# A change to a kernel

A Trainium2 kernel in raw Bass. Each change is traced through the code before it is run; then its result is given, and at the end why.

## The inputs

From the reference program:

~~~python
kernel_name = 'mk_decoder_preln_d1_seqx_r4_022de9'
~~~

The reference program's inputs, by name, type and shape:

~~~text
x: float32 [4, 512, 1024]
ctx_4096: float32 [4, 64, 1024]
mask_SxS2_bk0: bool [512, 64]
L0_attn_ln_w: float32 [1024]
L0_attn_ln_b: float32 [1024]
L0_attn_Wq: float32 [1024, 1024]
L0_attn_Wk: float32 [256, 1024]
L0_attn_Wv: float32 [256, 1024]
L0_attn_Wo: float32 [1024, 1024]
L0_xattn_w_q: float32 [1024, 1024]
L0_xattn_w_k: float32 [256, 1024]
L0_xattn_w_v: float32 [256, 1024]
L0_xattn_w_out: float32 [1024, 1024]
L0_ffn_route_w: float32 [8, 1024]
L0_ffn_A: float32 [8, 16, 1024]
L0_ffn_Bw: float32 [8, 1024, 16]
~~~

## The kernel

This version passes the check below. Parts that the changes do not touch are left out, as marked.

~~~python
from contextlib import ExitStack
import concourse.bass as bass
from concourse import mybir
F32 = mybir.dt.float32
F16 = mybir.dt.float16
BF16 = mybir.dt.bfloat16
I32 = mybir.dt.int32
U8 = mybir.dt.uint8
ACT = mybir.ActivationFunctionType
ALU = mybir.AluOpType
AX = mybir.AxisListType
P = 128
B, S, D = 4, 512, 1024
C = 64
H, G, DH = 32, 8, 32
R = H // G
E, LR = 8, 16
NT = S // P
KC = D // P
KV = G * DH
NQKV = D + 2 * KV
NR = G + H
EPS = 1e-5
QB = 127.0
MAGIC = 1.5 * 2.0**23
SHRINK = 1.0 / 64
MASKED = -3.3895313892515355e38
RSQRT_SEED = float(0x5F3759DF)
T_USES = NT + 4 * G + NT
MX_USES = NT * H + 2 * NT
S_USES = 3 * NT + NT * H
S_RING = 3
T_RING = 1
S_COUNT = [len(range(s, S_USES, S_RING)) for s in range(S_RING)]
POOL_CHUNKS = 3
class Chain:
    def __init__(self, eng, sem, base=0):
        self.eng, self.sem, self.base, self.n = eng, sem, base, 0
    def link(self, ins):
        self.n += 1
        ins.then_inc(self.sem, 1)
        self.eng.wait_ge(self.sem, self.base + self.n)
def bc(ap, axis, n):
    a = ap.unsqueeze(axis)
    shape = list(a.shape)
    shape[axis] = n
    return a.broadcast_to(shape)
def rsqrt(eng, ch, out, v, tmp, iters=3):
    ch.link(eng.tensor_scalar(out.bitcast(I32), v.bitcast(I32), -0.5, RSQRT_SEED, ALU.mult, ALU.add))
    for _ in range(iters):
        ch.link(eng.tensor_tensor(tmp, out, out, ALU.mult))
        ch.link(eng.tensor_tensor(tmp, tmp, v, ALU.mult))
        ch.link(eng.tensor_scalar(tmp, tmp, -0.5, 1.5, ALU.mult, ALU.add))
        ch.link(eng.tensor_tensor(out, out, tmp, ALU.mult))
PIECE = 8192
PIECES_K = KV * D // 16 // PIECE
PIECES_O = D * D // 16 // PIECE
def tile_stats(eng, ch, mean_var, parts, tile, held):
    eng.bn_stats(parts[:, 0:6], tile[:, 0:S])
    ch.link(eng.bn_stats(parts[:, 6:12], tile[:, S:D]))
    eng.memset(held, 0.0)
    ch.link(eng.bn_aggr(mean_var, parts))
STEPS = NT * H
PER_G = NT * R
EARLY = PER_G + 6
STACK_AT = {2: 0, 4: 1, 6: 2}
MAX_AT = 11
SPLIT_AT = MAX_AT - 1
DVE_LINKS_A = 95
LOTS = (("keys", KV, 0), ("values", KV, D + KV), ("queries", D, KV), ("output", D, None))
def round_weights(nc, wqT, wkT, wvT, woT, wk_lanes, wo_lanes, Wt, Wo, wm, cst):
    ctx = ExitStack()
    with ctx:
        def sb(name, shape, dt):
            return ctx.enter_context(nc.sbuf_tensor("w_" + name, shape, dt))
        def sem(name):
            return ctx.enter_context(nc.semaphore("w_" + name))
        raw = [sb(f"raw_{name}", [P, KC, width], F32) for name, width, _ in LOTS]
        lanes = sb("lanes", [P, 2, 1 + PIECE], F32)
        ones = sb("ones", [P, P], F32)
        magic = sb("magic", [P, 1], F32)
        wsum = sb("wsum", [P, 4], F32)
        wr = sb("wr", [P, 4], F32)
        psW = [ctx.enter_context(nc.psum_tensor(f"psW{n}", [P, 1], F32)) for n in range(4)]
        lanes_in = [sem(f"lanes_in{i}") for i in range(2)]
        lanes_clear = sem("lanes_clear")
        piece_summed = sem("piece_summed")
        raw_in = [sem(f"raw_in{n}") for n in range(4)]
        fixed = sem("fixed")
        summed = sem("summed")
        totalled = sem("totalled")
        scaled = sem("scaled")
        rounded = sem("rounded")
        dve_links = sem("dve_links")
        block = ctx.enter_context(nc.Block())
        @block.sync
        def _(sp):
            for n, src in enumerate((wkT, wvT, wqT, woT)):
                sp.dma_start(raw[n][:], src.rearrange("(k p) n -> p k n", p=P)).then_inc(raw_in[n], 16)
        @block.gpsimd
        def _(pool):
            pool.wait_ge(lanes_clear, 1)
            for i in range(PIECES_K + PIECES_O):
                src, j = (wk_lanes, i) if i < PIECES_K else (wo_lanes, i - PIECES_K)
                if i >= 2:
                    pool.wait_ge(piece_summed, i - 1)
                pool.dma_start(lanes[0:P:8, i % 2, 1:], src[:, j * PIECE:(j + 1) * PIECE]).then_inc(lanes_in[i % 2], 16)
        @block.tensor
        def _(pe):
            pe.wait_ge(fixed, 2)
            for n in range(4):
                if n == 0:
                    pe.wait_ge(piece_summed, PIECES_K)
                elif n < 3:
                    pe.wait_ge(summed, n)
                else:
                    pe.wait_ge(piece_summed, PIECES_K + PIECES_O)
                pe.matmul(psW[n][:], ones[:], wsum[:, n:n + 1], start=True, stop=True).then_inc(totalled, 1)
        @block.scalar
        def _(act):
            for n in range(4):
                if n == 3:
                    for i in range(PIECES_K, PIECES_K + PIECES_O):
                        last = i == PIECES_K + PIECES_O - 1
                        act.wait_ge(lanes_in[i % 2], 16 * (i // 2 + 1))
                        act.wait_ge(piece_summed, i)
                        src = lanes[:, i % 2, 1 if i == PIECES_K else 0:]
                        act.activation(src, src, ACT.Abs,
                                       accum_out=wsum[:, 3:4] if last else lanes[:, (i + 1) % 2, 0:1]).then_inc(piece_summed, 1)
                act.wait_ge(scaled, n + 1)
                for k in range(KC):
                    act.activation(raw[n][:, k, :], raw[n][:, k, :], ACT.Identity, scale=wr[:, n:n + 1],
                                   bias=magic[:]).then_inc(rounded, 1)
        @block.vector
        def _(dve):
            ch = Chain(dve, dve_links)
            dve.memset(ones[:], 1.0).then_inc(fixed, 1)
            dve.memset(magic[:], MAGIC).then_inc(fixed, 1)
            dve.memset(lanes[:], 0.0).then_inc(lanes_clear, 1)
            def limit(n):
                _, width, col = LOTS[n]
                for k in range(KC):
                    w = raw[n][:, k, :]
                    dve.wait_ge(rounded, KC * n + k + 1)
                    ch.link(dve.tensor_scalar(w, w, MAGIC + 1, MAGIC - 1, ALU.min, ALU.max))
                    dve.tensor_scalar(Wo[:, k, :] if col is None else Wt[:, k, col:col + width], w, MAGIC, None,
                                      ALU.subtract)
            for n, (name, width, _) in enumerate(LOTS):
                dve.wait_ge(raw_in[n], 16)
                if n == 0:
                    dve.wait_ge(lanes_clear, 1)
                    for i in range(PIECES_K):
                        last = i == PIECES_K - 1
                        dve.wait_ge(lanes_in[i % 2], 16 * (i // 2 + 1))
                        if i > 0:
                            dve.wait_ge(piece_summed, i)
                        dve.tensor_reduce(wsum[:, 0:1] if last else lanes[:, (i + 1) % 2, 0:1],
                                          lanes[:, i % 2, 1 if i == 0 else 0:], AX.X, ALU.add,
                                          apply_absolute_value=True).then_inc(piece_summed, 1)
                elif n < 3:
                    dve.tensor_reduce(wsum[:, n:n + 1], raw[n][:].rearrange("p k n -> p (k n)"), AX.X, ALU.add,
                                      apply_absolute_value=True).then_inc(summed, 1)
                if n > 0:
                    limit(n - 1)
                dve.wait_ge(totalled, n + 1)
                ch.link(dve.tensor_scalar(wm[:, n:n + 1], psW[n][:], 1.0 / (D * width), EPS, ALU.mult, ALU.max))
                dve.reciprocal(wr[:, n:n + 1], wm[:, n:n + 1]).then_inc(scaled, 1)
            limit(3)
            ch.link(dve.tensor_scalar(cst[:, 0:1], wm[:, 0:1], wm[:, 2:3], DH**-0.5 / SHRINK**2, ALU.mult, ALU.mult))
            ch.link(dve.tensor_scalar(cst[:, 1:2], wm[:, 1:2], 1.0 / SHRINK, None, ALU.mult))
            ch.link(dve.tensor_scalar(cst[:, 2:3], cst[:, 1:2], QB, None, ALU.mult))
            ch.link(dve.tensor_scalar(cst[:, 3:4], wm[:, 3:4], 1.0 / QB, None, ALU.mult))
def phase_a(nc, x, ln_w, ln_b, cos, sin, ident, x1, Wt, Wo, cst):
    ctx = ExitStack()
    with ctx:
        def sb(name, shape, dt):
            return ctx.enter_context(nc.sbuf_tensor("a_" + name, shape, dt))
        def pb(name, shape, dt=F32):
            return ctx.enter_context(nc.psum_tensor("a_" + name, shape, dt))
        def sem(name):
            return ctx.enter_context(nc.semaphore("a_" + name))
        lnw = sb("lnw", [P, D], F32)
        lnb = sb("lnb", [P, D], F32)
        cs = sb("cs", [P, NT, DH], F32)
        sn = sb("sn", [P, NT, DH], F32)
        id32 = sb("id32", [P, P], F32)
        id16 = sb("id16", [P, P], F16)
        magic = sb("magic", [P, 1], F32)
        xt = sb("xt", [P, NT, D], F32)
        y = sb("y", [P, 2, D], F32)
        qi = sb("qi", [P, 2, D], F16)
        aT = sb("aT", [P, KC, S], F16)
        oT = sb("oT", [P, 2, KC, P], F16)
        qs = sb("qs", [P, 2, NQKV], F32)
        rot = sb("rot", [P, NR * DH], F32)
        rot2 = sb("rot2", [P, NR * DH], F32)
        heads = sb("heads", [P, NT, NR, 3 * DH], F16)
        st = sb("st", [P, 3, 1 + R, S], F16)
        Vs = sb("Vs", [P, NT, G, 2 * DH + 1], F16)
        att = sb("att", [P, NT, D], F32)
        pt = sb("pt", [P, 2, NT, S], F32)
        lo = sb("lo", [P, 2, NT, S], F16)
        bn = sb("bn", [P, NT, 12], F32)
        mv = sb("mv", [P, NT, 2], F32)
        va = sb("va", [P, NT], F32)
        held = sb("held", [P, 1 + NT], F32)
# ... lines 207 to 225 left out
        O = [bank[:, 0:NT * (DH + 1)].rearrange("p (t c) -> p t c", t=NT) for bank in psO]
# ... lines 227 to 265 left out
        def t_act(t):
            return t_place["act", t]
        def t_stack(g, n):
            return t_place["stack", g, n]
        def t_max(g):
            return t_place["max", g]
        def t_out(t):
            return t_place["out", t]
        def s_proj(t, n):
            return 3 * t + n
        def s_score(step):
            return 3 * NT + step
        @block.sync
        def _(sp):
            sp.dma_start(id32[:], ident).then_inc(ident_in, 16)
            sp.dma_start(cs[:], cos.rearrange("(t p) d -> p t d", p=P)).then_inc(consts, 16)
            sp.dma_start(sn[:], sin.rearrange("(t p) d -> p t d", p=P)).then_inc(consts, 16)
            sp.dma_start(lnw[:], ln_w.partition_broadcast(P)).then_inc(consts, 16)
            sp.dma_start(lnb[:], ln_b.partition_broadcast(P)).then_inc(consts, 16)
            with sp.Fori(0, B) as b:
                for t in range(NT):
                    sp.wait_ge(x1_out[t], 16 * b + 16)
                    sp.dma_start(xt[:, t, :], x[bass.ds(b, 1), t * P:(t + 1) * P, :].rearrange("o p n -> (o p) n")).then_inc(x_in[t], 16)
                for g in range(G):
                    sp.wait_ge(t_free, T_RING + b * T_USES + t_max(g) + 1)
                    for r in range(R):
                        sp.dma_start(st[96:98, g % 3, 1 + r, :], ms[2 * r:2 * r + 2, g % 2, :]).then_inc(max_row[g % 2], 16)
                for t in range(NT):
                    sp.wait_ge(x1_ready, b * NT + t + 1)
                    sp.dma_start(x1[bass.ds(b, 1), t * P:(t + 1) * P, :].rearrange("o p n -> (o p) n"), xt[:, t, :]).then_inc(x1_out[t], 16)
            for t in range(NT):
                sp.wait_ge(x1_out[t], 16 * B + 16)
        @block.tensor
        def _(pe):
            pe.wait_ge(ident_cast, 1)
            with pe.Fori(0, B) as b:
                def t_bank(use):
                    pe.wait_ge(t_free, b * T_USES + use + 1)
                    return psT[use % T_RING]
                def m_bank(use):
                    pe.wait_ge(m_free, b * MX_USES + use + 1)
                    return psM[use % 2]
                def s_bank(use):
                    s = use % S_RING
                    pe.wait_ge(s_free[s], b * S_COUNT[s] + use // S_RING + 1)
                    return psS[s]
                def transpose_act(t):
                    pe.wait_ge(q_int, b * NT + t + 1)
                    bank = t_bank(t_act(t))
                    for k in range(KC):
                        mm = pe.transpose(bank[:, k * P:(k + 1) * P], qi[:, t % 2, k * P:(k + 1) * P], id16[:])
                    mm.then_inc(t_full, 1)
                def project(t):
                    pe.wait_ge(t_free, b * T_USES + T_RING + t_act(t) + 1)
                    for n in range(3):
                        bank = s_bank(s_proj(t, n))
                        for k in range(KC):
                            mm = pe.matmul(bank[:], aT[:, k, t * P:(t + 1) * P], Wt[:, k, n * S:(n + 1) * S],
                                           start=(k == 0), stop=(k == KC - 1))
                        mm.then_inc(s_full[s_proj(t, n) % S_RING], 1)
                def stack(g, n):
                    if g == 0 and n == 0:
                        pe.wait_ge(heads_hi, b * 2 * NT + 2 * NT)
                        pe.wait_ge(heads_lo, b * 3 * NT + 3 * NT)
                    bank = t_bank(t_stack(g, n))
                    lot = ([g, G + R * g], [G + R * g + 1, G + R * g + 2], [G + R * g + 3])[n]
                    for i, h in enumerate(lot):
                        for t in range(NT):
                            mm = pe.transpose(bank[0:96, i * S + t * P:i * S + (t + 1) * P], heads[:, t, h, :], id16[:])
                    mm.then_inc(t_full, 1)
                def rows(w):
                    g, r, t = w // PER_G, w // NT % R, w % NT
                    pe.wait_ge(t_free, b * T_USES + T_RING + t_stack(g, (r + 1) // 2) + 1)
                    bank = m_bank(w)
                    pe.matmul(bank[:], st[0:96, g % 3, 1 + r, t * P:(t + 1) * P], st[0:96, g % 3, 0, :],
                              start=True, stop=True).then_inc(m_full, 1)
                def max_rows(g):
                    pe.wait_ge(max_ready, b * G + g + 1)
                    bank = t_bank(t_max(g))
                    for t in range(NT):
                        mm = pe.transpose(bank[0:2 * R, t * P:(t + 1) * P],
                                          nml[:, g % 2, t, :, :].rearrange("p r a -> p (r a)"), id16[:])
                    mm.then_inc(t_full, 1)
                def scores(step):
                    g, r, c = step // PER_G, step // NT % R, step % NT
                    if step % PER_G == 0:
                        pe.wait_ge(max_row[g % 2], b * 16 * R * (G // 2) + 16 * R * (g // 2 + 1))
                    use = s_score(step)
                    bank = s_bank(use)
                    pe.matmul(bank[:], st[0:98, g % 3, 0, c * P:(c + 1) * P], st[0:98, g % 3, 1 + r, :],
                              start=True, stop=True).then_inc(s_full[use % S_RING], 1)
                def weigh(h, t):
                    g = h // R
# ... lines 359 to 418 left out
                def t_take(use):
                    act.wait_ge(t_full, b * T_USES + use + 1)
                    return psT[use % T_RING]
                def s_take(use):
                    s = use % S_RING
                    act.wait_ge(s_full[s], b * S_COUNT[s] + use // S_RING + 1)
                    return psS[s], s_free[s]
                def normalise(t):
                    if t == 0:
                        act.wait_ge(ln_scale, b + 1)
                    if t >= 2:
                        act.wait_ge(q_int, b * NT + t - 1)
                    act.activation(y[:, t % 2, :], xt[:, t, :], ACT.Identity, scale=rs[:, t:t + 1],
                                   bias=va[:, t:t + 1]).then_inc(xhat, 1)
                def to_integers(t):
                    act.wait_ge(tok_scale, b * NT + t + 1)
                    act.activation(y[:, t % 2, :], y[:, t % 2, :], ACT.Identity, scale=sq[:, t:t + 1],
                                   bias=magic[:]).then_inc(q_magic, 1)
                def lay_act(t):
                    bank = t_take(t_act(t))
                    act.activation(aT[:, :, t * P:(t + 1) * P], bank[:].rearrange("p (k q) -> p k q", k=KC),
                                   ACT.Copy).then_inc(t_free, 1)
                def projected(t):
                    if t >= 2:
                        act.wait_ge(rot_cos, b * NT + t - 1)
                        act.wait_ge(heads_lo, b * 3 * NT + 3 * (t - 1))
                    for n in range(3):
                        bank, free = s_take(s_proj(t, n))
                        act.activation(qs[:, t % 2, n * S:(n + 1) * S], bank[:], ACT.Copy,
                                       scale=sx[:, t:t + 1]).then_inc(free, 1)
                def split_heads(t):
                    for n in range(3):
                        use = s_proj(t, n)
                        act.wait_ge(s_free[use % S_RING], b * S_COUNT[use % S_RING] + use // S_RING + 2)
                    act.activation(Vs[:, t, :, 0:DH], qs[:, t % 2, D + KV:NQKV].rearrange("p (g d) -> p g d", g=G),
                                   ACT.Copy).then_inc(v_hi, 1)
                    act.wait_ge(rot_done, b * NT + t + 1)
                    k_, q_ = rot[:, 0:KV].rearrange("p (h d) -> p h d", d=DH), rot[:, KV:].rearrange("p (h d) -> p h d", d=DH)
                    act.activation(heads[:, t, 0:G, 0:2 * DH].rearrange("p h (a d) -> p h a d", a=2),
                                   bc(k_, 2, 2), ACT.Copy).then_inc(heads_hi, 1)
                    act.activation(heads[:, t, G:NR, :].rearrange("p h (a d) -> p h a d", a=3)[:, :, 0:3:2, :],
                                   bc(q_, 2, 2), ACT.Copy).then_inc(heads_hi, 1)
                def lay_stack(g, n):
                    bank = t_take(t_stack(g, n))
                    first, num = ((0, 2), (2, 2), (4, 1))[n]
                    act.activation(st[0:96, g % 3, first:first + num, :].rearrange("p a q -> p (a q)"),
                                   bank[0:96, 0:num * S], ACT.Copy).then_inc(t_free, 1)
                def lay_max(g):
                    bank = t_take(t_max(g))
                    act.activation(ms[:, g % 2, :], bank[0:2 * R, 0:S], ACT.Copy).then_inc(t_free, 1)
                def exps(step):
                    h, c = divmod(step, NT)
                    if h >= 3 and c == 0:
                        act.wait_ge(pv_done, b * H + h - 2)
                    bank, free = s_take(s_score(step))
                    act.activation(pts[h % 3][:, c, :], bank[:], ACT.Exp, scale=cst[:, 0:1]).then_inc(free, 1)
# ... lines 475 to 508 left out
        @block.gpsimd
        def _(pool):
            with pool.Fori(0, B) as b:
                def scale_ln(t):
                    pool.wait_ge(xhat, b * NT + t + 1)
                    if t == 0:
                        pool.wait_ge(consts, 64)
                    pool.tensor_tensor(y[:, t % 2, :], y[:, t % 2, :], lnw[:], ALU.mult).then_inc(xw, 1)
                def rotate(t):
                    for n in range(3):
                        use = s_proj(t, n)
                        pool.wait_ge(s_free[use % S_RING], b * S_COUNT[use % S_RING] + use // S_RING + 2)
                    if t >= 1:
                        pool.wait_ge(heads_hi, b * 2 * NT + 2 * t)
                        pool.wait_ge(heads_lo, b * 3 * NT + 3 * t)
                    pool.tensor_tensor(rot[:].rearrange("p (h d) -> p h d", d=DH),
                                       qs[:, t % 2, 0:NR * DH].rearrange("p (h d) -> p h d", d=DH),
                                       bc(cs[:, t, :], 1, NR), ALU.mult).then_inc(rot_cos, 1)
                scale_ln(0)
                scale_ln(1)
                for t in range(NT):
                    if t + 2 < NT:
                        scale_ln(t + 2)
                    rotate(t)
                for h in range(H):
                    for c in range(POOL_CHUNKS):
                        use = s_score(NT * h + c)
                        pool.wait_ge(s_free[use % S_RING], b * S_COUNT[use % S_RING] + use // S_RING + 2)
                        ins = pool.tensor_tensor(los[h % 3][:, c, :], pts[h % 3][:, c, :], pt_hi[h % 3][:, c, :], ALU.subtract)
                    ins.then_inc(lo_pool, 1)
        @block.vector
        def _(dve):
# ... lines 541 to 552 left out
            with dve.Fori(0, B) as b:
                ch = Chain(dve, dve_links, b * DVE_LINKS_A)
                def m_take(use):
                    dve.wait_ge(m_full, b * MX_USES + use + 1)
                    return psM[use % 2]
                for t in range(NT):
                    dve.wait_ge(x_in[t], 16 * b + 16)
                    tile_stats(dve, ch, mv[:, t, :], bn[:, t, :], xt[:, t, :], held[:, 0:1])
                ch.link(dve.tensor_scalar(va[:], mv[:, :, 1], 1.0 + EPS, EPS * EPS, ALU.mult, ALU.add))
                rsqrt(dve, ch, rs[:], va[:], tmp[:])
                ch.link(dve.tensor_scalar(va[:], mv[:, :, 0], -1.0, None, ALU.mult))
                dve.tensor_tensor(va[:], va[:], rs[:], ALU.mult).then_inc(ln_scale, 1)
                def shift_ln(t):
                    dve.wait_ge(xw, b * NT + t + 1)
                    ch.link(dve.tensor_tensor(y[:, t % 2, :], y[:, t % 2, :], lnb[:], ALU.add))
                    ch.link(dve.tensor_reduce(am[:, t:t + 1], y[:, t % 2, :], AX.X, ALU.max, apply_absolute_value=True))
                    ch.link(dve.tensor_scalar(am[:, t:t + 1], am[:, t:t + 1], EPS, None, ALU.max))
                    ch.link(dve.tensor_scalar(sx[:, t:t + 1], am[:, t:t + 1], SHRINK / QB, None, ALU.mult))
                    ch.link(dve.reciprocal(sq[:, t:t + 1], am[:, t:t + 1]))
                    dve.tensor_scalar(sq[:, t:t + 1], sq[:, t:t + 1], QB, None, ALU.mult).then_inc(tok_scale, 1)
                def quantise(t):
                    dve.wait_ge(q_magic, b * NT + t + 1)
                    if t >= 2:
                        dve.wait_ge(t_full, b * T_USES + t_act(t - 2) + 1)
                    dve.tensor_scalar(qi[:, t % 2, :], y[:, t % 2, :], MAGIC, QB, ALU.subtract, ALU.min).then_inc(q_int, 1)
                def rotate(t):
                    for n in range(3):
                        use = s_proj(t, n)
                        dve.wait_ge(s_free[use % S_RING], b * S_COUNT[use % S_RING] + use // S_RING + 2)
                    src = qs[:, t % 2, 0:NR * DH].rearrange("p (h d) -> p h d", d=DH)
                    dst = rot2[:].rearrange("p (h d) -> p h d", d=DH)
                    hd = DH // 2
                    ch.link(dve.tensor_tensor(dst[:, :, 0:hd], src[:, :, hd:DH], bc(sn[:, t, 0:hd], 1, NR), ALU.mult))
                    ch.link(dve.tensor_tensor(dst[:, :, hd:DH], src[:, :, 0:hd], bc(sn[:, t, hd:DH], 1, NR), ALU.mult))
                    dve.wait_ge(rot_cos, b * NT + t + 1)
                    dve.tensor_tensor(rot[:], rot[:], rot2[:], ALU.add).then_inc(rot_done, 1)
                    dve.wait_ge(v_hi, b * NT + t + 1)
                    dve.tensor_tensor(Vs[:, t, :, DH + 1:], qs[:, t % 2, D + KV:NQKV].rearrange("p (g d) -> p g d", g=G),
# ... lines 591 to 598 left out
                def maxima(w):
                    g, r, t = w // PER_G, w // NT % R, w % NT
                    bank = m_take(w)
                    dve.tensor_reduce(nm[:, g % 2, t, r:r + 1], bank[:], AX.X, ALU.max, negate=True).then_inc(m_free, 1)
                def split_max(g):
                    dve.wait_ge(m_free, 2 + b * MX_USES + NT * R * (g + 1))
                    ch.link(dve.tensor_copy(nml[:, g % 2, :, :, 0], nm[:, g % 2, :, :]))
                    dve.tensor_tensor(nml[:, g % 2, :, :, 1], nm[:, g % 2, :, :], nml[:, g % 2, :, :, 0],
                                      ALU.subtract).then_inc(max_ready, 1)
                def low(h, c):
                    use = s_score(NT * h + c)
                    dve.wait_ge(s_free[use % S_RING], b * S_COUNT[use % S_RING] + use // S_RING + 2)
                    ins = dve.tensor_tensor(los[h % 3][:, c, :], pts[h % 3][:, c, :], pt_hi[h % 3][:, c, :], ALU.subtract)
                    if c == NT - 1:
                        ins.then_inc(lo_dve, 1)
                def divide(h):
                    dve.wait_ge(pv_done, b * H + h + 1)
                    ch.link(dve.reciprocal(rc[:, h % 2, :], O[h % 2][:, :, DH]))
                    dve.tensor_tensor(att[:, :, h * DH:(h + 1) * DH], O[h % 2][:, :, 0:DH], bc(rc[:, h % 2, :], 2, DH),
                                      ALU.mult).then_inc(o_free, 1)
# ... lines 619 to 630 left out
                for step in range(STEPS):
# ... lines 632 to 639 left out
                    if h >= 3 and c == 2:
                        divide(h - 3)
                for c in range(POOL_CHUNKS, NT):
                    low(H - 1, c)
                for h in range(H - 3, H):
                    divide(h)
                dve.wait_ge(o_free, 2 + (b + 1) * H)
                ch.link(dve.tensor_reduce(oam[:], att[:], AX.X, ALU.max, apply_absolute_value=True))
                ch.link(dve.tensor_scalar(oam[:], oam[:], cst[:, 1:2], EPS, ALU.mult, ALU.max))
                ch.link(dve.reciprocal(osq[:], oam[:]))
                ch.link(dve.tensor_scalar(osx[:], oam[:], cst[:, 3:4], None, ALU.mult))
                dve.tensor_scalar(osq[:], osq[:], cst[:, 2:3], None, ALU.mult).then_inc(o_scale, 1)
                for t in range(NT):
                    dve.wait_ge(o_magic, b * NT + t + 1)
                    dve.wait_ge(t_full, b * T_USES + (t_out(t - 2) if t >= 2 else t_act(NT - 2 + t)) + 1)
                    dve.tensor_scalar(qi[:, t % 2, :], y[:, t % 2, :], MAGIC, QB, ALU.subtract, ALU.min).then_inc(o_int, 1)
                for t in range(NT):
                    for n in range(2):
                        bank = m_take(NT * H + 2 * t + n)
                        half = xt[:, t, n * S:(n + 1) * S]
                        ins = dve.scalar_tensor_tensor(half, bank[:], osx[:, t:t + 1], half, ALU.mult, ALU.add)
                        ins.then_inc(m_free, 1)
                    dve.wait_ge(m_free, 2 + b * MX_USES + NT * H + 2 * t + 2)
                    dve.memset(tmp[:, t:t + 1], 0.0).then_inc(x1_ready, 1)
                assert ch.n == DVE_LINKS_A, ch.n
UP = 64.0
GP = G // 2
HC = KC // 2
NH = 2 * R
NE = E * LR
Q_USES = 2 + G + NT
W_USES = 4 * NT
X_USES = 2 * NT + GP * NT + 2 * NT + 2 * NT + NT
SPLITS = (("wq", KC * D), ("wout", KC * D), ("wk", KC * KV), ("wv", KC * KV), ("ra", KC * (NE + E)), ("bw", D))
DVE_LINKS_B = 102
def split_weights(nc, sources, parts):
    ctx = ExitStack()
    with ctx:
        raw = {n: ctx.enter_context(nc.sbuf_tensor("s_raw_" + n, [P, cols], F32)) for n, cols in SPLITS}
        raw_in = {n: ctx.enter_context(nc.semaphore("s_raw_in_" + n)) for n, _ in SPLITS}
        high = ctx.enter_context(nc.semaphore("s_high"))
        block = ctx.enter_context(nc.Block())
        @block.sync
        def _(sp):
            for n, cols in SPLITS:
                src = sources[n]
                k = src.shape[0] // P
                sp.dma_start(raw[n][:].rearrange("p (k n) -> p k n", k=k),
                             src.rearrange("(k p) n -> p k n", p=P)).then_inc(raw_in[n], 16)
        @block.scalar
        def _(act):
            for n, cols in SPLITS:
                act.wait_ge(raw_in[n], 16)
                act.activation(parts[n][0], raw[n][:], ACT.Copy, scale=UP).then_inc(high, 1)
        @block.vector
        def _(dve):
            for i, (n, cols) in enumerate(SPLITS):
                dve.wait_ge(high, i + 1)
                dve.scalar_tensor_tensor(parts[n][1], raw[n][:], UP, parts[n][0], ALU.mult, ALU.subtract)
def phase_b(nc, x1, ctxT, mask, ident, out, parts):
    ctx = ExitStack()
    with ctx:
        def sb(name, shape, dt):
            return ctx.enter_context(nc.sbuf_tensor("b_" + name, shape, dt))
        def pb(name, shape, dt=F32):
            return ctx.enter_context(nc.psum_tensor("b_" + name, shape, dt))
        def sem(name):
            return ctx.enter_context(nc.semaphore("b_" + name))
        def cols(name, k):
            return [p.rearrange("p (k n) -> p k n", k=k) for p in parts[name]]
        wq, wout, wk, wv, ra = (cols(n, KC) for n in ("wq", "wout", "wk", "wv", "ra"))
        bw = parts["bw"]
        def pair(name, shape):
            return [sb(name + "_hi", shape, F16), sb(name + "_lo", shape, F16)]
# ... lines 714 to 749 left out
        O = psV[:, 0:4 * 2 * (DH + 1)].rearrange("p (a h c) -> p a h c", a=4, h=2)
# ... lines 751 to 765 left out
        def x_ln(t, n):
            return 2 * t + n
        def x_p(u):
            return 2 * NT + u
        def x_att(t, n):
            return 2 * NT + GP * NT + 2 * t + n
        def x_ln3(t, n):
            return x_att(NT, 0) + 2 * t + n
        def x_wh(t):
            return x_ln3(NT, 0) + t
        def q_heads(g):
            return 2 + g
        def q_exp(t):
            return 2 + G + t
        def k_hi_count(b):
            return b * (4 + 2 + G)
        @block.sync
        def _(sp):
            sp.dma_start(idf[:], ident).then_inc(ident_in, 16)
            sp.dma_start(mk[:], mask.rearrange("(t p) c -> p t c", p=P)).then_inc(mask_in, 16)
            with sp.Fori(0, B) as b:
                for t in range(NT):
                    sp.wait_ge(x_out[t], 16 * b + 16)
                    sp.dma_start(xt[:, t, :], x1[bass.ds(b, 1), t * P:(t + 1) * P, :].rearrange("o p n -> (o p) n")).then_inc(x_in[t], 16)
                sp.wait_ge(ctx_lo, b + 1)
                sp.dma_start(cf[:], ctxT[bass.ds(b, 1), :, :].rearrange("o (k p) c -> p (o k) c", p=P)).then_inc(ctx_in, 16)
                for t in range(NT):
                    sp.wait_ge(out_ready, b * NT + t + 1)
                    sp.dma_start(out[bass.ds(b, 1), t * P:(t + 1) * P, :].rearrange("o p n -> (o p) n"), xt[:, t, :]).then_inc(x_out[t], 16)
            for t in range(NT):
                sp.wait_ge(x_out[t], 16 * B + 16)
        @block.tensor
        def _(pe):
            pe.wait_ge(ident_in, 16)
            pe.wait_ge(fixed, 6)
            with pe.Fori(0, B) as b:
                def x_bank(use):
                    pe.wait_ge(x_free, b * X_USES + use + 1)
                    return psX[use % 2]
                def q_bank(use):
                    pe.wait_ge(q_free, b * Q_USES + use + 1)
                    return psQ[use % 2]
                def products(bank, terms, first=True, last=True):
                    for i, (l, r) in enumerate(terms):
                        mm = pe.matmul(bank, l, r, start=(first and i == 0), stop=(last and i == len(terms) - 1))
                    return mm
                def three(l, r):
                    return [(l[0], r[0]), (l[0], r[1]), (l[1], r[0])]
                def at(pair_, *key):
                    return [p[key] for p in pair_]
                def transpose_z(t, use):
                    pe.wait_ge(z_ready, b * 2 * NT + (0 if use == x_ln else NT) + t + 1)
                    for n in range(2):
                        bank = x_bank(use(t, n))
                        for j in range(HC):
                            k = HC * n + j
                            mm = pe.transpose(bank[:, j * P:(j + 1) * P], z[:, t % 2, k * P:(k + 1) * P], idf[:])
                        mm.then_inc(x_full, 1)
# ... lines 824 to 837 left out
                def project_queries(g, half):
                    if g == 0 and half == 0:
                        pe.wait_ge(x_free, b * X_USES + 2 + 2 * NT)
                    bank = q_bank(q_heads(g)) if half == 0 else psQ[q_heads(g) % 2]
                    terms = []
                    for k in range(HC * half, HC * half + HC):
                        terms += three([p[:, k, g * P:(g + 1) * P] for p in wq], [c[:, k, :] for c in zT])
                    mm = products(bank[:], terms, first=(half == 0), last=(half == 1))
                    if half == 1:
                        mm.then_inc(q_full, 1)
                def scores(u):
                    gp, t = divmod(u, NT)
                    if t == 0:
                        pe.wait_ge(q_free, b * Q_USES + 2 + q_heads(2 * gp + 1) + 1)
                    pe.wait_ge(c_free, b * GP * NT + u + 1)
                    pe.matmul(psC[:], idb[:], bc(mb[:, t, :], 1, NH), start=True, stop=False)
                    for i in range(2):
                        g = 2 * gp + i
                        q = [p[:, g, t * P:(t + 1) * P] for p in qT]
                        mm = products(psC[:, R * i:R * i + R, :], three(q, [p[:, g] for p in kB]), first=False, last=(i == 1))
                    mm.then_inc(c_full, 1)
                def transpose_p(u):
                    pe.wait_ge(p_ready, b * GP * NT + u + 1)
                    bank = x_bank(x_p(u))
                    for j in range(4):
                        mm = pe.transpose(bank[:, j * P:(j + 1) * P],
                                          sc[:, u % 2, 2 * j:2 * j + 2, :].rearrange("p h c -> p (h c)"), idf[:])
                    mm.then_inc(x_full, 1)
                def weigh(u):
                    gp, t = divmod(u, NT)
                    pe.wait_ge(x_free, b * X_USES + 2 + x_p(u) + 1)
                    pe.wait_ge(v_free, b * GP * NT + u + 1)
                    for j in range(4):
                        g = 2 * gp + j // 2
                        mm = products(O[:, j, :, :], three([p[:, u % 2, j, :] for p in pT], [p[:, g] for p in vB]))
                    mm.then_inc(v_full, 1)
                def attend_out(t):
                    if t == 0:
                        pe.wait_ge(v_free, b * GP * NT + 1 + GP * NT)
                    for n in range(2):
                        bank = x_bank(x_att(t, n))
                        for j in range(HC):
                            k = HC * n + j
                            mm = pe.transpose(bank[:, j * P:(j + 1) * P], att[:, t, k * P:(k + 1) * P], idf[:])
                        mm.then_inc(x_full, 1)
                def w_bank(use):
                    pe.wait_ge(w_free, b * W_USES + use + 1)
                    return psW[use % 2]
                def project_out(t):
                    pe.wait_ge(x_free, b * X_USES + 2 + x_att(t, 1) + 1)
                    for n in range(2):
                        bank = w_bank(2 * t + n)
                        terms = []
                        for k in range(KC):
                            terms += three([c[:, k, t * P:(t + 1) * P] for c in oT], [p[:, k, n * S:(n + 1) * S] for p in wout])
                        products(bank[:], terms).then_inc(w_full, 1)
                def expert_rows(t):
                    pe.wait_ge(x_free, b * X_USES + 2 + x_ln3(t, 1) + 1)
                    bank = q_bank(q_exp(t))
                    terms = []
                    for k in range(KC):
                        terms += three([c[:, k, t * P:(t + 1) * P] for c in zT], [p[:, k, :] for p in ra])
                    products(bank[:, 0:NE + E], terms).then_inc(q_full, 1)
                def transpose_wh(t):
                    pe.wait_ge(wh_ready, b * NT + t + 1)
                    bank = x_bank(x_wh(t))
                    pe.transpose(bank[:, 0:P], wh[:].rearrange("p e r -> p (e r)"), idf[:]).then_inc(x_full, 1)
                def expert_out(t):
                    pe.wait_ge(x_free, b * X_USES + 2 + x_wh(t) + 1)
                    for n in range(2):
                        bank = w_bank(2 * NT + 2 * t + n)
                        products(bank[:], three([p[:, t % 2, :] for p in whT],
                                                [p[:, n * S:(n + 1) * S] for p in bw])).then_inc(w_full, 1)
# ... lines 911 to 941 left out
        def _(act):
            with act.Fori(0, B) as b:
                def high(use, dst, src_cols=None, view=None):
                    act.wait_ge(x_full, b * X_USES + use + 1)
                    bank = psX[use % 2]
                    src = bank[:] if src_cols is None else bank[:, 0:src_cols]
                    if view is not None:
                        src = src.rearrange("p (k q) -> p k q", k=view)
                    act.activation(dst, src, ACT.Copy).then_inc(x_hi, 1)
                def normalise(t, second):
                    act.wait_ge(ln_scale, 2 * b + (2 if second else 1))
                    if second or t >= 2:
                        last = (x_ln3(t - 2, 1) if t >= 2 else x_ln(t + 2, 1)) if second else x_ln(t - 2, 1)
                        act.wait_ge(x_full, b * X_USES + last + 1)
                    act.activation(z[:, t % 2, :], xt[:, t, :], ACT.Identity, scale=rs[:, t:t + 1],
                                   bias=va[:, t:t + 1]).then_inc(z_ready, 1)
                def lay_z(t, use):
                    for n in range(2):
                        high(use(t, n), zT[0][:, HC * n:HC * n + HC, t * P:(t + 1) * P], view=HC)
                def queries(g):
                    act.wait_ge(q_full, b * Q_USES + q_heads(g) + 1)
                    act.activation(qT[0][:, g, :], psQ[q_heads(g) % 2][:], ACT.Copy, scale=1.0 / UP).then_inc(q_hi, 1)
# ... lines 964 to 999 left out
                for t in range(2):
                    normalise(t, True)
                for t in range(NT):
                    lay_z(t, x_ln3)
                    if t + 2 < NT:
                        normalise(t + 2, True)
                for t in range(NT):
                    high(x_wh(t), whT[0][:, t % 2, :], src_cols=P)
        @block.vector
        def _(dve):
# ... lines 1010 to 1026 left out
            dve.wait_ge(mask_in, 16)
            dve.tensor_scalar(mb[:], mk[:], -MASKED, MASKED, ALU.mult, ALU.add).then_inc(fixed, 1)
            dve.memset(eqm[:], 0.0).then_inc(fixed, 1)
            dve.wait_ge(fixed, 6)
            links = ch.n
            with dve.Fori(0, B) as b:
                ch = Chain(dve, dve_links, links + b * DVE_LINKS_B)
                def low(use, pair_key, src_cols=None, view=None):
                    hi, lo = pair_key
                    dve.wait_ge(x_hi, b * X_USES + use + 1)
                    bank = psX[use % 2]
                    src = bank[:] if src_cols is None else bank[:, 0:src_cols]
                    if view is not None:
                        src = src.rearrange("p (k q) -> p k q", k=view)
                    dve.tensor_tensor(lo, src, hi, ALU.subtract).then_inc(x_free, 1)
                def stats(t):
                    tile_stats(dve, ch, mv[:, t, :], bn[:, t, :], xt[:, t, :], held[:, 0:1])
                def ln_factors():
                    ch.link(dve.tensor_scalar(va[:], mv[:, :, 1], EPS, None, ALU.add))
                    rsqrt(dve, ch, rs[:], va[:], tmp[:])
                    ch.link(dve.tensor_scalar(va[:], mv[:, :, 0], -1.0, None, ALU.mult))
                    dve.tensor_tensor(va[:], va[:], rs[:], ALU.mult).then_inc(ln_scale, 1)
                def low_z(t, use):
                    for n in range(2):
                        key = (slice(None), slice(HC * n, HC * n + HC), slice(t * P, (t + 1) * P))
                        low(use(t, n), (zT[0][key], zT[1][key]), view=HC)
                def low_queries(g):
                    dve.wait_ge(q_hi, k_hi_count(b) + 6 + g + 1)
                    dve.scalar_tensor_tensor(qT[1][:, g, :], psQ[q_heads(g) % 2][:], 1.0 / UP, qT[0][:, g, :],
                                             ALU.mult, ALU.subtract).then_inc(q_free, 1)
                def less_max(u):
                    dve.wait_ge(c_full, b * GP * NT + u + 1)
                    ch.link(dve.tensor_reduce(nmax[:, u % 2, :], psC[:], AX.X, ALU.max, negate=True))
                    if u >= 2:
                        dve.wait_ge(x_full, b * X_USES + x_p(u - 2) + 1)
                    dve.tensor_tensor(sc[:, u % 2], psC[:], bc(nmax[:, u % 2, :], 2, C), ALU.add).then_inc(c_free, 1)
                def divide(u):
                    gp, t = divmod(u, NT)
                    dve.wait_ge(v_full, b * GP * NT + u + 1)
                    ch.link(dve.reciprocal(rc[:], O[:, :, :, DH]))
                    dve.tensor_tensor(att[:, t, gp * NH * DH:(gp + 1) * NH * DH].rearrange("p (a h d) -> p a h d", a=4, h=2),
                                      O[:, :, :, 0:DH], bc(rc[:], 3, DH), ALU.mult).then_inc(v_free, 1)
                def add_residual(t, base, scale):
                    for n in range(2):
                        use = base + 2 * t + n
                        half = xt[:, t, n * S:(n + 1) * S]
                        dve.wait_ge(w_full, b * W_USES + use + 1)
                        dve.scalar_tensor_tensor(half, psW[use % 2][:], scale, half, ALU.mult, ALU.add).then_inc(w_free, 1)
                    dve.wait_ge(w_free, 2 + b * W_USES + base + 2 * t + 2)
                dve.wait_ge(ctx_hi, b + 1)
# ... lines 1077 to 1110 left out
                def low_att(t):
                    for n in range(2):
                        key = (slice(None), slice(HC * n, HC * n + HC), slice(t * P, (t + 1) * P))
                        low(x_att(t, n), (oT[0][key], oT[1][key]), view=HC)
# ... lines 1115 to 1145 left out
def build(nc, x, wqT, wkT, wvT, woT, wk_lanes, wo_lanes, ln_w, ln_b, cos, sin, ident, ctxT, mask, xwq, xwk, xwv, xwout, ra, bw, out):
    x1 = nc.dram_tensor("x1", (B, S, D), F32, kind="Internal").ap()
    with (
        nc.sbuf_tensor("Wt", [P, KC, NQKV], F16) as Wt,
        nc.sbuf_tensor("Wo", [P, KC, D], F16) as Wo,
        nc.sbuf_tensor("wm", [P, 4], F32) as wm,
        nc.sbuf_tensor("cst", [P, 4], F32) as cst,
# ... lines 1153 to 1156 left out
    with ctx:
        parts = {n: [ctx.enter_context(nc.sbuf_tensor(f"{n}_{p}", [P, cols], F16))[:] for p in ("hi", "lo")]
# ... lines 1159 to 1161 left out
def kernel(x, ctx_4096, mask_SxS2_bk0, L0_attn_ln_w, L0_attn_ln_b, L0_attn_Wq, L0_attn_Wk, L0_attn_Wv, L0_attn_Wo,
# ... lines 1163 to 1194 left out
    aps = {n: nc.dram_tensor(n, a.shape, mybir.dt.from_np(a.dtype), kind="ExternalInput").ap() for n, a in arrays.items()}
    out = nc.dram_tensor("out", (B, S, D), mybir.dt.float32, kind="ExternalOutput").ap()
# ... lines 1197 to 1200 left out
~~~

## The check

Each version is built for the chip and then run in the instruction-level simulator with its race detector on. The run must end, and the outputs must be finite and agree with the reference within bounds. A version can fail by a data race, a semaphore race, a deadlock, NaN or inf, wrong values, a read of memory that it has not written, or a refusal by the build. The simulator fills memory that was never written with NaN and refuses most reads of bytes that still belong to an earlier tile.

## Change 1, to the kernel above

~~~diff
--- before.py
+++ after.py
@@ -52,7 +52,7 @@
         ch.link(eng.tensor_tensor(tmp, tmp, v, ALU.mult))
         ch.link(eng.tensor_scalar(tmp, tmp, -0.5, 1.5, ALU.mult, ALU.add))
         ch.link(eng.tensor_tensor(out, out, tmp, ALU.mult))
-PIECE = 8192
+PIECE = 4096
 PIECES_K = KV * D // 16 // PIECE
 PIECES_O = D * D // 16 // PIECE
 def tile_stats(eng, ch, mean_var, parts, tile, held):
@@ -76,15 +76,18 @@
         def sem(name):
             return ctx.enter_context(nc.semaphore("w_" + name))
         raw = [sb(f"raw_{name}", [P, KC, width], F32) for name, width, _ in LOTS]
-        lanes = sb("lanes", [P, 2, 1 + PIECE], F32)
+        lanes_k = sb("lanes_k", [P, 2, 1 + PIECE], F32)
+        lanes_o = sb("lanes_o", [P, 2, 1 + PIECE], F32)
         ones = sb("ones", [P, P], F32)
         magic = sb("magic", [P, 1], F32)
         wsum = sb("wsum", [P, 4], F32)
         wr = sb("wr", [P, 4], F32)
         psW = [ctx.enter_context(nc.psum_tensor(f"psW{n}", [P, 1], F32)) for n in range(4)]
-        lanes_in = [sem(f"lanes_in{i}") for i in range(2)]
+        lanes_k_in = [sem(f"lanes_k_in{i}") for i in range(2)]
+        lanes_o_in = [sem(f"lanes_o_in{i}") for i in range(2)]
         lanes_clear = sem("lanes_clear")
-        piece_summed = sem("piece_summed")
+        summed_k = sem("summed_k")
+        summed_o = sem("summed_o")
         raw_in = [sem(f"raw_in{n}") for n in range(4)]
         fixed = sem("fixed")
         summed = sem("summed")
@@ -95,48 +98,68 @@
         block = ctx.enter_context(nc.Block())
         @block.sync
         def _(sp):
+            for i in range(2):
+                sp.wait_ge(lanes_k_in[i], 16)
             for n, src in enumerate((wkT, wvT, wqT, woT)):
                 sp.dma_start(raw[n][:], src.rearrange("(k p) n -> p k n", p=P)).then_inc(raw_in[n], 16)
         @block.gpsimd
         def _(pool):
             pool.wait_ge(lanes_clear, 1)
-            for i in range(PIECES_K + PIECES_O):
-                src, j = (wk_lanes, i) if i < PIECES_K else (wo_lanes, i - PIECES_K)
+            for i in range(PIECES_K):
                 if i >= 2:
-                    pool.wait_ge(piece_summed, i - 1)
-                pool.dma_start(lanes[0:P:8, i % 2, 1:], src[:, j * PIECE:(j + 1) * PIECE]).then_inc(lanes_in[i % 2], 16)
+                    pool.wait_ge(summed_k, i - 1)
+                pool.dma_start(lanes_k[0:P:8, i % 2, 1:], wk_lanes[:, i * PIECE:(i + 1) * PIECE]).then_inc(lanes_k_in[i % 2], 16)
         @block.tensor
         def _(pe):
             pe.wait_ge(fixed, 2)
             for n in range(4):
                 if n == 0:
-                    pe.wait_ge(piece_summed, PIECES_K)
+                    pe.wait_ge(summed_k, PIECES_K)
                 elif n < 3:
                     pe.wait_ge(summed, n)
                 else:
-                    pe.wait_ge(piece_summed, PIECES_K + PIECES_O)
+                    pe.wait_ge(summed_o, PIECES_O)
                 pe.matmul(psW[n][:], ones[:], wsum[:, n:n + 1], start=True, stop=True).then_inc(totalled, 1)
         @block.scalar
         def _(act):
-            for n in range(4):
-                if n == 3:
-                    for i in range(PIECES_K, PIECES_K + PIECES_O):
-                        last = i == PIECES_K + PIECES_O - 1
-                        act.wait_ge(lanes_in[i % 2], 16 * (i // 2 + 1))
-                        act.wait_ge(piece_summed, i)
-                        src = lanes[:, i % 2, 1 if i == PIECES_K else 0:]
-                        act.activation(src, src, ACT.Abs,
-                                       accum_out=wsum[:, 3:4] if last else lanes[:, (i + 1) % 2, 0:1]).then_inc(piece_summed, 1)
+            def load(i):
+                act.dma_start(lanes_o[0:P:8, i % 2, 1:], wo_lanes[:, i * PIECE:(i + 1) * PIECE]).then_inc(lanes_o_in[i % 2], 16)
+            def add_up(pieces):
+                for i in pieces:
+                    act.wait_ge(lanes_o_in[i % 2], 16 * (i // 2 + 1))
+                    if i > 0:
+                        act.wait_ge(summed_o, i)
+                    src = lanes_o[:, i % 2, 1 if i == 0 else 0:]
+                    act.activation(src, src, ACT.Abs, accum_out=(wsum[:, 3:4] if i == PIECES_O - 1 else
+                                                                 lanes_o[:, (i + 1) % 2, 0:1])).then_inc(summed_o, 1)
+                    if i + 2 < PIECES_O:
+                        act.wait_ge(summed_o, i + 1)
+                        load(i + 2)
+            def divide(n):
                 act.wait_ge(scaled, n + 1)
                 for k in range(KC):
                     act.activation(raw[n][:, k, :], raw[n][:, k, :], ACT.Identity, scale=wr[:, n:n + 1],
                                    bias=magic[:]).then_inc(rounded, 1)
+            act.wait_ge(lanes_clear, 2)
+            for i in range(2):
+                act.wait_ge(lanes_k_in[i], 16)
+            for i in range(2):
+                load(i)
+            third = PIECES_O // 3
+            add_up(range(third))
+            divide(0)
+            divide(1)
+            add_up(range(third, 2 * third))
+            divide(2)
+            add_up(range(2 * third, PIECES_O))
+            divide(3)
         @block.vector
         def _(dve):
             ch = Chain(dve, dve_links)
             dve.memset(ones[:], 1.0).then_inc(fixed, 1)
             dve.memset(magic[:], MAGIC).then_inc(fixed, 1)
-            dve.memset(lanes[:], 0.0).then_inc(lanes_clear, 1)
+            dve.memset(lanes_k[:], 0.0).then_inc(lanes_clear, 1)
+            dve.memset(lanes_o[:], 0.0).then_inc(lanes_clear, 1)
             def limit(n):
                 _, width, col = LOTS[n]
                 for k in range(KC):
@@ -146,18 +169,16 @@
                     dve.tensor_scalar(Wo[:, k, :] if col is None else Wt[:, k, col:col + width], w, MAGIC, None,
                                       ALU.subtract)
             for n, (name, width, _) in enumerate(LOTS):
-                dve.wait_ge(raw_in[n], 16)
                 if n == 0:
-                    dve.wait_ge(lanes_clear, 1)
                     for i in range(PIECES_K):
-                        last = i == PIECES_K - 1
-                        dve.wait_ge(lanes_in[i % 2], 16 * (i // 2 + 1))
+                        dve.wait_ge(lanes_k_in[i % 2], 16 * (i // 2 + 1))
                         if i > 0:
-                            dve.wait_ge(piece_summed, i)
-                        dve.tensor_reduce(wsum[:, 0:1] if last else lanes[:, (i + 1) % 2, 0:1],
-                                          lanes[:, i % 2, 1 if i == 0 else 0:], AX.X, ALU.add,
-                                          apply_absolute_value=True).then_inc(piece_summed, 1)
+                            dve.wait_ge(summed_k, i)
+                        dve.tensor_reduce(wsum[:, 0:1] if i == PIECES_K - 1 else lanes_k[:, (i + 1) % 2, 0:1],
+                                          lanes_k[:, i % 2, 1 if i == 0 else 0:], AX.X, ALU.add,
+                                          apply_absolute_value=True).then_inc(summed_k, 1)
                 elif n < 3:
+                    dve.wait_ge(raw_in[n], 16)
                     dve.tensor_reduce(wsum[:, n:n + 1], raw[n][:].rearrange("p k n -> p (k n)"), AX.X, ALU.add,
                                       apply_absolute_value=True).then_inc(summed, 1)
                 if n > 0:
~~~

### Trace

1. Hunks in order.
 - `PIECE` goes from 8192 to 4096. `PIECES_K` = 256·1024/16/4096 = 4 and `PIECES_O` = 1024·1024/16/4096 = 16.
 - `lanes` is split into `lanes_k` and `lanes_o`, `lanes_in` into `lanes_k_in` and `lanes_o_in`, and `piece_summed` into `summed_k` and `summed_o`.
 - SP waits for both `lanes_k_in` before the four `raw` loads.
 - Pool loads only the key pieces.
 - PE waits on `summed_k` and `summed_o`.
 - ACT gets `load`, `add_up` and `divide`, loads the output pieces itself, and mixes their sums with the divisions.
 - DVE clears two buffers. It drops `dve.wait_ge(lanes_clear, 1)`, and `dve.wait_ge(raw_in[n], 16)` moves from the head of the loop over LOTS into `elif n < 3`.

2. Space and build. Old `lanes` took 2·8193·4 = 65544 bytes per partition, and the two new buffers take 2·(2·4097·4) = 65552, a growth of 8 bytes. Three semaphores are added. `act.dma_start` is a DMA on the ACT queue, which the Trainium skill's DMA page lists as HWDGE. It is a plain fp32 copy with no cast and no accumulate, into `lanes_o[0:P:8, ...]`, the same partition step 8 on dim 0 that Pool uses. Source shape [16, 4096] matches destination [16, 4096]. Nothing illegal shows here.

3. Key pieces on Pool and DVE. Pool waits `lanes_clear` ≥ 1, and the first DVE increment of that semaphore is the memset of `lanes_k`. VectorE is strict FIFO, so could the `lanes_o` memset give the first count? It is issued second on one engine, so count 1 stands for `lanes_k`. Pieces 0 and 1 load slots 0 and 1. Piece 2 waits `summed_k` ≥ 1 and piece 3 waits ≥ 2, so each slot is read before it is refilled. DVE i=0 reads slot 0 from column 1 and writes column 0 of slot 1. i=1 waits `lanes_k_in[1]` ≥ 16 and `summed_k` ≥ 1. i=3, the last, waits `lanes_k_in[1]` ≥ 32 and writes `wsum[:, 0:1]`. A load writes `1:`, so column 0 never meets it.

4. The dropped `lanes_clear` wait on DVE. Does the reduce read memset zeros unordered? It waits `lanes_k_in` ≥ 16, and that DMA was issued only after Pool passed `lanes_clear` ≥ 1. The chain runs memset, Pool, DMA, reduce, so the removal is covered.

5. The output pieces on ACT. `act.wait_ge(lanes_clear, 2)` covers the `lanes_o` memset before `load(0)` and `load(1)`. `third` = 16 // 3 = 5, so the ranges are 0..4, 5..9 and 10..15, all 16 pieces.
 - i=0: waits `lanes_o_in[0]` ≥ 16, works in place on slot 0 columns 1 onward, and sends its sum to slot 1 column 0. Then `act.wait_ge(summed_o, 1)` precedes `load(2)` into slot 0.
 - i=1: waits `lanes_o_in[1]` ≥ 16 and `summed_o` ≥ 1, reads slot 1 with column 0, and sends the sum to slot 0 column 0 while load 2 fills columns 1 onward. The bytes are disjoint.
 - i=7: waits `lanes_o_in[1]` ≥ 64, which is loads 1, 3, 5 and 7.
 - i=15: waits `lanes_o_in[1]` ≥ 128 and writes `wsum[:, 3:4]`. Loads stop at piece 15, issued after i=13.
 Two loads never share a semaphore in flight, because load i+2 is issued after load i was waited on. This part closes.

6. Deadlock. SP and ACT need `lanes_k_in` of the first two pieces, which need only `lanes_clear`. ACT sums pieces 0..4 alone, then needs `scaled` ≥ 1. DVE gives that after `summed_k` 4, PE and `totalled` 1. DVE n=1 needs `raw_in[1]`, then in `limit(0)` `rounded` 1..8 from `divide(0)`. n=2 is alike. For n=3 DVE runs `limit(2)` on `rounded` 17..24 from `divide(2)`, then `totalled` 4, which needs `summed_o` 16 from ACT's last range. ACT has left `divide(2)` by then. `limit(3)` follows `divide(3)`. No cycle exists.

7. The moved `raw_in` wait. Who now orders the SP load of `raw[0]` before its readers? The waits on `raw_in` are now only `dve.wait_ge(raw_in[n], 16)` under `elif n < 3`, so n=1 and n=2. The n=0 and n=3 semaphores are incremented and never waited on.
 The first reader of `raw[0]` is `act.activation(raw[n][:, k, :], raw[n][:, k, :], ACT.Identity, ...)` in `divide(0)`, behind `act.wait_ge(scaled, 1)`. Behind `scaled` 1 stand `totalled` 1, then PE's wait on `summed_k` ≥ 4, then the DVE reduces and the `wk_lanes` DMAs into `lanes_k`. The key sum is taken from `lanes_k`, not from `raw[0]`, so nothing in that chain has seen `raw_in[0]`.

8. Could the chain cover it indirectly? SP waits for `lanes_k_in` before it issues `raw[0]`, which orders that load after the lanes and gives no order before ACT. ACT also waits on `lanes_k_in` and `lanes_o_in`, which belong to other DMAs. DVE waits `raw_in[1]` only after it has signalled `scaled` 1, so that wait is no ancestor of `divide(0)`. The Trainium skill's DMA page says completion is not FIFO per issuing engine and that the ordering available is the completion semaphore. The 1 MiB write of `raw[0]` and ACT's in-place read and write are therefore unordered.

9. The same for `raw[3]`. `divide(3)` waits `scaled` ≥ 4, which descends from `summed_o` 16 and `totalled` 4. Those rest on `lanes_o`, `raw_in[1]` and `raw_in[2]`, and none of them on `raw_in[3]`. The 4 MiB load of `raw[3]` is likewise unordered with ACT. `raw[1]` and `raw[2]` are covered: DVE passes `raw_in[n]` before the reduce, and `scaled` n+1 follows.

10. Weighing. The unordered pair on `raw[0]` exists on every schedule, because ordering is missing and not merely late. It is met at `divide(0)`, ahead of `divide(3)`. The five output pieces ahead of `divide(0)` make a timely landing plausible. That outcome depends on timing while the missing order does not. The forecast is a data race on `raw[0]`, then on `raw[3]`, reported by the race detector.

Verdict before the run: it fails with a data race (chance of passing: 4 in 100).

### Result

The version failed with a data race.

~~~text
RaceCondition: Single-core race (core 0)
READ(w_raw_keys) without proper synchronization with prior op WRITE(w_raw_keys) that updates w_raw_in0 to 16, but this READ only waited on w_raw_in0 >= 0. The prior op is SDMA packets on HWDGE queue of SP (qSPDynamicHW) engines 0,1,2,3,4,5,6,7,8,9,10,11,12,13,14,15 (#0 on engine 0).
Prior Instruction I-54 :  SP DMACopy wait:S[w_lanes_k_in1]>=16 out=[dt.float32@w_raw_keys_set:[[2048, 128], [256, 8], [1, 256]]] in=[dt.float32@wkT_set:[[256, 128], [32768, 8], [1, 256]]] queue=qSPDynamicHW mode=Copy oob_is_err=True cce_op=AluOpType.bypass single_packet=False ant_dge_precooked=True  update:S[w_raw_in0]+=16
Current Instruction I-110 : ACT Activation wait:S[w_scaled]>=1 out=[dt.float32@w_raw_keys_set:[[2048, 128], [1, 256]]] in=[dt.float32@w_raw_keys_set:[[2048, 128], [1, 256]], dt.float32@w_magic_set:[[1, 128], [1, 1]], dt.float32@w_wr_set:[[4, 128], [1, 1]], 0] func=ActivationFunctionType.Identity  update:S[w_rounded]++1
~~~

## Trying a fix

Step 7 names this fault and step 9 its twin. `w_raw_in0` is `raw_in[0]`. The prior instruction is SP's `raw[0]` load, and the current one is the activation in `divide(0)`, waiting only for `w_scaled` >= 1. ACT must wait inside `divide(n)`, which also covers `raw[3]` and leaves DVE's key sums independent of the raw load.

~~~diff
--- before.py
+++ after.py
@@ -138,4 +138,5 @@
             def divide(n):
                 act.wait_ge(scaled, n + 1)
+                act.wait_ge(raw_in[n], 16)
                 for k in range(KC):
                     act.activation(raw[n][:, k, :], raw[n][:, k, :], ACT.Identity, scale=wr[:, n:n + 1],
~~~

Each activation on `raw[n]` now follows its load's full count, and `limit(n)` inherits that order through `rounded`. The raw loads need only the first two key pieces, so the wait closes no cycle. Each `raw_in` semaphore gets one increment of 16, so its wait is exact. No space is added. A remaining risk is a hidden fault in the new output-piece loop or a rounding change from smaller pieces; steps 3 to 6 argue against the first. Chance of passing: 93 in 100.

The patched version passed the check.

The run confirms that the patched version has no data race the detector reports and that its values agree; it was not run on a chip. The patch cures both unordered pairs, though no run tested `raw[3]` alone. "ACT must wait inside `divide(n)`" is too strong: DVE could wait for n = 0 and n = 3 just before `reciprocal`, after its key sums. For n = 1 and n = 2 the added wait is redundant. No part of the change is given up.

## Why change 1 failed

Before the change, the head wait `dve.wait_ge(raw_in[n], 16)` stood before `reciprocal(...).then_inc(scaled, 1)` for every n, so `act.wait_ge(scaled, n + 1)` carried it to ACT. The deciding rule is the Trainium skill's DMA page: data has landed only at the full completion increment. A chip can therefore be harmed: ACT may read stale bytes, or the load may overwrite rounded weights. How often is not run.

The trace in hindsight. The forecast was right. Steps 7 and 8 decided it. The message settles only the pair on `raw[0]`. The second fault, in step 9 on `raw[3]`, is not named by the message and rests on the code; the patched version closes it with the same added line. Step 10's remark that a timely landing is plausible is a guess, not run. The 16 source rows in step 2 rest on left-out lines; the `// 16` in `PIECES_K` and `PIECES_O` agrees with them.

To carry over. When a DMA wait moves from the head of a loop into one branch, list, for each trip that no longer makes the wait, every reader and writer of the loaded bytes, on every engine, that inherited it through a later semaphore. A sum taken from a second copy of the data does not show that the first copy has landed.
